# A change to a kernel

A Trainium2 kernel in raw Bass. Each change is traced through the code before it is run; then its result is given, and at the end why.

## The inputs

From the reference program:

~~~python
kernel_name = 'mk_conv_preact_d4_conv_nhwc64_r2_331e58'
~~~

The reference program's inputs, by name, type and shape:

~~~text
x: float32 [8, 128, 128, 32]
L0_conv_w1: float32 [32, 4]
L0_conv_wg: float32 [4, 32, 32]
L0_conv_w2: float32 [32, 4]
L1_conv_kernel: float32 [4, 4]
L2_conv_W_qk: float32 [288, 32]
L2_conv_b_qk: float32 [288]
L2_conv_temperature: float32 [4]
L3_conv_W1: float32 [32, 9]
L3_conv_b1: float32 [9]
L3_conv_gamma: float32 [32]
L3_conv_beta: float32 [32]
~~~

## The kernel

This version passes the check below. Parts that the changes do not touch are left out, as marked.

~~~python
import numpy as np
import concourse.bass as bass
from concourse import mybir
from contextlib import ExitStack
P = 128
B, H, W, C = 8, 128, 128, 32
G = P // C
NS = B // G
PIX = W * H
MULTI = 4
HEADS, WS = 4, 8
CK = C // HEADS
NWIN = W // WS
N = WS * WS
TAPS = 4
OW, OH = 5, 13
PW, PH = OW + TAPS - 1, OH + TAPS - 1
STRIPS = -(-W // OW)
PATCHES = -(-H // OH)
HPAD = OH * PATCHES + TAPS - 1
LAST_W = W - OW * (STRIPS - 1)
COLS = 96
# ... lines 23 to 28 stand in the diff
    ("keep", 2 * P), ("wq", HEADS * N), ("bq", (NWIN // 2) * P), ("w9", COLS), ("b9", G * K9),
    ("shift", 3 * P), ("mean8", P), ("w1", MULTI), ("gamma", 1), ("beta", 1), ("gn_eps", 1), ("bn_eps", 1),
    ("root", 1), ("minus", 1),
]
AT, _n = {}, 0
for _name, _size in FIELDS:
# ... lines 35 to 37 left out
def build(nc, x, consts, choose, out):
# ... lines 39 to 41 left out
    ds = bass.ds
    ctx = ExitStack()
    with ctx:
        def sb(name, cols):
            return ctx.enter_context(nc.sbuf_tensor(name, [P, cols], fp32))
        def sem(name):
            return ctx.enter_context(nc.semaphore(name))
        X = sb("X", NS * PIX)
        cst = sb("cst", NCONST)
        ST = sb("ST", NS * 4 * H)
        MW = NWIN * NWIN * (C + 1)
        work = sb("work", MW + 7168)
        stats = sb("stats", 64 * 6)
        mv = sb("mv", 2)
        co = sb("co", 16)
        l0s = sb("l0s", 2 * MULTI)
        vall = sb("vall", 4 * NS)
        bns = sb("bns", 16)
        ps = ctx.enter_context(nc.psum_tensor("ps", [P, 8, BANK], fp32))
        X3 = X[:, :].rearrange("p (w h) -> p w h", h=H)
        X5 = X[:, :].rearrange("p (b w h) -> p b w h", w=W // 4, h=H)
        X4 = X[:, :].rearrange("p (j w h) -> p j w h", w=NWIN, h=H)
        def c(name, rows=slice(0, P)):
            a, n = AT[name]
            return cst[rows, a:a + n]
        ident = c("ident")
# ... lines 68 to 71 left out
        rstd, nmr, minus_mean = co[:, 0:1], co[:, 1:2], co[:, 2:3]
        ve = co[:, 3:4]
        def columns(s, w):
            return X5[:, ds(s * 4, 4), ds(w, 1), :].rearrange("p b o h -> p (b o) h")
        def rows4(v):
            return v.rearrange("p (b h) -> p b h", b=4)
        def part(at, shape):
            n = int(np.prod(shape))
            v = work[:, at:at + n]
            names = "abcdef"[:len(shape)]
            pat = "p (" + " ".join(names) + ") -> p " + " ".join(names)
            return v.rearrange(pat, **{k: s for k, s in zip(names[1:], shape[1:])}), at + n
        LOADS, LW = 4, 8
        stage, _e = part(0, [LOADS, G, LW * C])
# ... lines 86 to 92 stand in the diff
        xw, _e = part(_e, [RING, 4, P])
        kh, _e = part(_e, [RING, 4, G, P])
        mh, _e = part(_e0, [RING, NWIN, G, C])
        sums, _ = part(_e, [8, P])
        xs, _ = part(_e0, [NWIN, HEADS, NWIN])
# ... lines 98 to 120 stand in the diff
        s_wk = sem("wk_scaled")
        s_stage = sem("stage_ended")
        s_passed = sem("wait_passed")
        s_load = [sem(f"chunk_loaded{u}") for u in range(LOADS)]
        s_lined = sem("chunk_lined_up")
        s_in = sem("bank_transposed")
        s_inst = sem("bank_measured")
        s_bank = sem("bank_copied")
        s_aggr = sem("moments_ready")
        s_pool = sem("pool_step")
        s_y = sem("y_ready")
        s_zp = sem("z_summed")
        s_zs = rsem("z_ready", "act")
        s_w2 = rsem("w2_summed", "pe")
        s_x1 = rsem("x1_written", "dve")
        s_strip = sem("strip_ready")
        s_zero = sem("buffers_zeroed")
        s_pt = sem("patches_transposed")
        s_pc = rsem("patches_copied", "act")
        s_cv = sem("half_filtered")
        s_x2 = rsem("x2_written", "dve")
        s_xn = sem("windows_normalised")
        s_wt = sem("windows_projected")
        s_xw = rsem("xw_ready", "act")
        s_kh = rsem("kh_ready", "dve")
        s_m = rsem("m_summed", "pe")
        s_mc = rsem("m_copied", "act")
        s_sp = sem("sums_projected")
        s_st = sem("sums_step")
        s_mh = sem("mh_ready")
        s_r = sem("r_summed")
        s_rc = rsem("r_copied", "act")
# ... lines 153 to 174 stand in the diff
        def alone(eng):
            eng.sem_inc(s_passed, 1)
        def stage_end(eng, s, k):
            eng.drain().then_inc(s_stage, 1)
# ... lines 179 to 186 stand in the diff
        @block.sync
        def _(sp):
            sp.dma_start(cst[:, :], consts[:, :]).then_inc(s_const, 16)
            with sp.Fori(0, NS) as s:
                def load(n, u):
                    sp.dma_start(stage[:, u, :, :],
                                 x[ds(s * G, G), :, ds(n * LW, LW), :].rearrange("g h w c -> h g (w c)")
# ... lines 194 to 196 left out
                with sp.Fori(1, W // LW // LOADS) as i:
                    for u in range(LOADS):
                        sp.wait_ge(s_lined, s * 16 + i * 4 + (u - 3))
                        alone(sp)
                        load(i * LOADS + u, u)
                for k in range(STAGES):
                    if k == 5:
                        sp.dma_start(sel[:, :, :], choose[:, :, :]).then_inc(s_sel, 16)
                    stage_end(sp, s, k)
# ... lines 206 to 212 stand in the diff
                            sp.dma_start(o, ob[:, u, g, :, :, :].rearrange("p b w c -> p b (w c)")).then_inc(s_out[u], 16)
            for u in range(RING):
                sp.wait_ge(s_out[u], NS * 4 * 64 + 64)
        @block.tensor
        def _(pe):
            start_rings(pe, "pe")
            pe.sem_inc(s_in, 2 * RING)
            pe.sem_inc(s_cv, 2 * RING)
            pe.sem_inc(s_r, 2 * RING)
            pe.wait_ge(s_const, 16)
            with pe.Fori(0, NS) as s:
                with pe.Fori(0, W // LW // LOADS) as i:
                    for u in range(LOADS):
                        pe.wait_ge(s_lined, s * 16 + i * 4 + (u + 1))
                        for b in range(2):
                            pe.wait_ge(s_bank, s * 32 + i * 8 + (2 * u + b + 1))
                            for w in range(4):
                                last = pe.transpose(ps[:, 2 * u + b, w * H:(w + 1) * H],
                                                    lined[:, u % 2, 4 * b + w, :, :].rearrange("p g c -> p (g c)"), ident)
                            last.then_inc(s_in, 1)
                stage_end(pe, s, 0)
                def wg_sum(i, q):
# ... lines 235 to 237 left out
                    pe.wait_ge(s_zs, slot(s * 64 + i * 8 + q))
                    for jj in range(2):
                        for m in range(MULTI):
                            last = pe.matmul(ps[C * m:C * m + C, 2 * (q % 2) + jj, :], wg[:, 2 * jp + jj, m, :],
                                             yb[:, un, m, BANK * hh:BANK * hh + BANK], start=True, stop=True)
                    last.then_inc(s_zp, 1)
                def w2_sum(i, q):
                    jp, hh = q % 2, (q // 2) % 2
                    pe.wait_ge(s_zs, after(s * 64 + i * 8 + q))
                    if jp == 0:
                        pe.wait_ge(s_x1, slot(s * 32 + i * 4 + q // 2))
                    for jj in range(2):
                        j = 2 * jp + jj
                        last = pe.matmul(ps[C * j:C * j + C, 4 + hh, :], c("w2"), zb[:, q % 2, jj, :],
                                         start=True, stop=True)
                    last.then_inc(s_w2, 1)
# ... lines 254 to 257 left out
                with pe.Fori(1, 8) as i:
                    for q in range(8):
                        wg_sum(i, q)
                        w2_sum(i, q - 1)
                w2_sum(7, 7)
                stage_end(pe, s, 1)
                def to_patches(t, u):
# ... lines 265 to 271 stand in the diff
                def filtered(t, u):
                    pe.wait_ge(s_pc, after(s * STRIPS + t))
                    for hf in range(2):
# ... lines 275 to 290 stand in the diff
                    if hf == 0:
                        pe.wait_ge(s_xn, s * 16 + w1 + 1)
                    pe.wait_ge(s_xw, slot(nn))
                    pe.wait_ge(s_kh, slot(nn))
                    for what, bank in ((ident, 0), (c("wk"), 2)):
                        for pp in range(4):
                            h1 = 2 * (4 * hf + pp)
                            px = xn[:, xu, h1:h1 + 2, :, :].rearrange("p h j i -> p (h j i)")
                            o = ps[:, bank + hf, pp * P:pp * P + P]
                            if bank == 0:
                                pe.transpose(o, px, what)
                            else:
                                last = pe.matmul(o, px, what, start=True, stop=True)
                    last.then_inc(s_wt, 1)
                def m_sum(n, u):
                    nn = s * 32 + n
                    pe.wait_ge(s_xw, after(nn))
                    pe.wait_ge(s_kh, after(nn))
                    pe.wait_ge(s_mc, slot(nn))
                    for pp in range(4):
                        for g in range(G):
                            last = pe.matmul(ps[C * g:C * g + C, 4 + u, pp * P:pp * P + P],
                                             xw[:, u, pp, C * g:C * g + C], kh[:, u, pp, g, :],
                                             start=True, stop=True)
                    last.then_inc(s_m, 1)
# ... lines 316 to 331 left out
                for pr in range(NWIN // 2):
                    v = xs[:, 2 * pr:2 * pr + 2, :, :].rearrange("p a b c -> p (a b c)")
                    last = pe.matmul(ps[:, 6 + pr // 4, (pr % 4) * P:(pr % 4) * P + P], v, c("wk"), start=True, stop=True)
                last.then_inc(s_sp, 1)
                stage_end(pe, s, 3)
                def r_sum(w1, n, mu, hf):
# ... lines 338 to 340 left out
                    pe.wait_ge(s_rc, slot(nn))
# ... lines 342 to 344 left out
                    for hp in range(2):
                        for hd in range(HEADS):
                            mvg = mh[:, mu, 8 * hf + hp:8 * hf + hp + 7:2, :, hd * CK:hd * CK + CK]
                            o = ps[N * hp:N * hp + N, hf, :].rearrange("p (q g d) -> p q g d", q=4, g=G)
                            last = pe.matmul(o[:, :, :, hd * CK:hd * CK + CK], wq[:, hd, :], mvg,
                                             start=False, stop=(hd == HEADS - 1))
                    last.then_inc(s_r, 1)
                def r_back(n, u):
                    nn = s * 32 + n
                    pe.wait_ge(s_rc, after(nn))
                    pe.wait_ge(s_x3, slot(nn))
                    for q in range(4):
                        last = pe.transpose(ps[:, 2 + u, q * P:q * P + P], rs[:, u, q, :], ident)
                    last.then_inc(s_xt, 1)
# ... lines 359 to 361 left out
                with pe.Fori(0, 7) as i:
# ... lines 363 to 365 left out
                        r_back(w1 * 2 - 1, 1)
                        r_sum(w1, w1 * 2 + 1, 1 - u, 1)
                        r_back(w1 * 2, 0)
                r_sum(15, 30, 1, 0)
                r_back(29, 1)
                r_sum(15, 31, 1, 1)
# ... lines 372 to 380 stand in the diff
                            last = pe.matmul(ps[:, u, w * COLS:w * COLS + COLS], xc[:, u, w * H:w * H + H], c("w9"),
                                             start=True, stop=True)
                        last.then_inc(s_tp, 1)
                stage_end(pe, s, 5)
                for k in range(K9):
                    ki, kj = divmod(k, 3)
                    mvg = T[:, 2 - kj:2 - kj + W, :].rearrange("p w (g k) -> p w g k", k=K9)[:, :, :, k]
                    last = pe.matmul(ps[:, 7, :], shift[:, ki, :], mvg, start=(k == 0), stop=(k == K9 - 1))
                last.then_inc(s_sm, 1)
                pe.wait_ge(s_ss, s + 1)
                for b in range(4):
                    last = pe.transpose(ps[:, 6, b * H:b * H + H], s_rows[:, b * P:b * P + P], ident)
                last.then_inc(s_sm, 1)
                stage_end(pe, s, 6)
# ... lines 395 to 424 stand in the diff
            act.sem_inc(s_bank, 8)
            act.sem_inc(s_out[0], 64)
            act.sem_inc(s_out[1], 64)
            with act.Fori(0, NS) as s:
                with act.Fori(0, 4) as i:
                    for b in range(8):
                        act.wait_ge(s_inst, s * 32 + i * 8 + b + 1)
                        act.activation(X[:, ds(s * PIX + i * 8 * BANK + b * BANK, BANK)], ps[:, b, :], ACT.Copy
                                       ).then_inc(s_bank, 1)
                stage_end(act, s, 0)
                def gelu_y(n, u, m):
                    o = act.activation(yb[:, u, m, :], X[:, ds(s * PIX + n * 1024, 1024)], ACT.Gelu,
                                       scale=l0s[:, m:m + 1], bias=l0s[:, MULTI + m:MULTI + m + 1])
                    if m == MULTI - 1:
                        o.then_inc(s_y, 1)
                def gelu_z(i, q):
                    nn = s * 64 + i * 8 + q
                    act.wait_ge(s_zp, nn + 1)
                    act.wait_ge(s_w2, slot(nn))
# ... lines 444 to 446 left out
                def gates(i, last=False):
                    for un in range(2):
                        nxt = not (last and un == 1)
# ... lines 450 to 460 left out
                with act.Fori(0, STRIPS // 2) as i:
                    for u in range(2):
# ... lines 463 to 465 left out
                        act.activation(patch[:, u, :, :].rearrange("p a b -> p (a b)"),
                                       ps[:, 3 * u:3 * u + 3, :].rearrange("p a b -> p (a b)")[:, 0:PATCHES * P],
                                       ACT.Copy).then_inc(s_pc, 1)
                stage_end(act, s, 2)
                def copy_xw(n, u):
                    nn = s * 32 + n
                    act.wait_ge(s_wt, nn + 1)
                    act.wait_ge(s_m, slot(nn))
                    act.activation(xw[:, u, :, :].rearrange("p a b -> p (a b)"), ps[:, u, :], ACT.Copy
                                   ).then_inc(s_xw, 1)
                def copy_m(n, u):
                    nn = s * 32 + n
                    act.wait_ge(s_m, after(nn))
                    src = ps[:, 4 + u, :].rearrange("p (a b) -> p a b", b=N)[:, :, 0:C + 1]
                    dst = work[:, ds(n * (8 * (C + 1)), 8 * (C + 1))].rearrange("p (a b) -> p a b", b=C + 1)
                    act.activation(dst, src, ACT.Copy).then_inc(s_mc, 1)
# ... lines 482 to 490 left out
                def spread_m(w1, u):
                    act.wait_ge(s_r, s * 32 + w1 * 2 + 2)
                    for g in range(G):
                        src = work[C * g:C * g + C, ds(w1 * (NWIN * (C + 1)), NWIN * (C + 1))
                                   ].rearrange("p (a b) -> p a b", b=C + 1)[:, :, 0:C]
                        last = act.activation(mh[C * g:C * g + C, u, :, g, :], src, ACT.Copy)
                    last.then_inc(s_mh, 1)
                def copy_r(n, u):
                    nn = s * 32 + n
                    act.wait_ge(s_r, after(nn) + RING)
                    act.wait_ge(s_xt, slot(nn))
                    act.activation(rs[:, u, :, :].rearrange("p a b -> p (a b)"), ps[:, u, :], ACT.Copy
# ... lines 503 to 505 left out
                with act.Fori(0, 7) as i:
                    for u in range(2):
                        w1 = i * 2 + u
                        spread_m(w1 + 1, 1 - u)
                        copy_r(w1 * 2, 0)
                        copy_r(w1 * 2 + 1, 1)
                spread_m(15, 1)
# ... lines 513 to 548 stand in the diff
            start_rings(dve, "dve")
            dve.wait_ge(s_const, 16)
            dve.tensor_tensor(c("wk"), c("wk"), c("temp"), ALU.mult)
            dve.tensor_tensor(c("bk"), c("bk"), c("temp"), ALU.mult).then_inc(s_wk, 1)
            dve.wait_ge(s_wk, 1)
            with dve.Fori(0, NS) as s:
                def measure(i, u):
                    for b in range(2 * u, 2 * u + 2):
                        dve.wait_ge(s_in, after(s * 32 + i * 8 + b) + RING)
                        dve.bn_stats(stats[:, ds(i * 48 + 6 * b, 6)], ps[:, b, :]).then_inc(s_inst, 1)
                def moments(n):
                    dve.drain()
                    dve.bn_aggr(mv[:, :], stats[:, 0:6 * n]).then_inc(s_aggr, 1)
                with dve.Fori(0, 4) as i:
                    for u in range(LOADS):
                        dve.wait_ge(s_load[u], s * 64 + i * 16 + 16)
                        dve.wait_ge(s_in, s * 32 + i * 8 + (2 * u + 2))
                        dve.tensor_copy(lined[:, u % 2, :, :, :],
                                        stage[:, u, :, :].rearrange("p g (w c) -> p w g c", c=C)).then_inc(s_lined, 1)
                        if u:
                            measure(i, u - 1)
# ... lines 570 to 584 stand in the diff
                    o = strip[:, u, 1:1 + H, lo:hi].rearrange("p h w -> p w h")
                    dve.tensor_scalar(o, X3[:, ds(s * W + t * OW + (lo - 1), hi - lo), :], rstd, nmr,
                                      ALU.mult, ALU.add).then_inc(s_strip, 1)
                half = OH * PATCHES // 2
                def add_filtered(t, u, ow):
                    nn = s * (2 * STRIPS) + t * 2
                    w0 = s * W + t * OW
                    for hf in range(2):
                        dve.wait_ge(s_cv, after(nn + hf) + RING)
                        rows = ((0, 5),) if hf == 0 else ((0, 4), (4, 5))
                        for k0, k1 in rows:
                            h0 = hf * half + k0 * OH
                            nk, nh = k1 - k0, min(OH, H - h0)
                            src = ps[:, 6 + hf, 0:5 * COLS].rearrange("p (k n) -> p k n", n=COLS)[:, k0:k1, 0:ow * OH]
                            src = src.rearrange("p k (w h) -> p w k h", h=OH)[:, :, :, 0:nh]
# ... lines 600 to 623 stand in the diff
                    dve.tensor_scalar(xn[:, u, :, :, :].rearrange("p h j i -> p j i h"),
                                      X4[:, ds(s * 8, 8), ds(w1, 1), :].rearrange("p j a (i h) -> p (j a) i h", i=WS),
                                      rstd, nmr, ALU.mult, ALU.add).then_inc(s_xn, 1)
                def keys(n, u):
                    nn = s * 32 + n
                    dve.wait_ge(s_wt, nn + 1)
                    dve.wait_ge(s_m, slot(nn))
                    for hp in range(2):
                        rows = slice(N * hp, N * hp + N)
                        k_in = ps[rows, 2 + u, :].rearrange("p (a g d) -> p a g d", a=4, g=G)
                        bias = c("bk", rows).rearrange("p (o g d) -> p o g d", o=1, g=G).broadcast_to([N, 4, G, C])
                        o = kh[rows, u, :, :, N * hp:N * hp + C]
                        last = dve.tensor_tensor(o, k_in, bias, ALU.add)
                    last.then_inc(s_kh, 1)
# ... lines 638 to 640 left out
                with dve.Fori(0, 7) as i:
# ... lines 642 to 648 left out
                dve.wait_ge(s_mc, after(s * 32 + 31))
                dve.tensor_copy(xs[:, :, :, :], mall[:, :, :, C:C + 1].rearrange("p a b o -> p a o b"
# ... lines 651 to 653 left out
                dve.scalar_tensor_tensor(
                    sums, c("bk").rearrange("p (o n) -> p o n", o=1).broadcast_to([P, 8, P]), float(N),
                    ps[:, 6:8, :].rearrange("p a (b n) -> p (a b) n", n=P), ALU.mult, ALU.add).then_inc(s_st, 1)
                dve.wait_ge(s_st, s * 2 + 2)
                for par in range(2):
                    keep = c("keep")[:, par * P:par * P + P].rearrange("p (o n) -> p o n", o=1).broadcast_to([P, 8, P])
# ... lines 660 to 682 stand in the diff
                dve.drain()
                dve.memset(T[:, 0:2, :], 0.0)
                dve.memset(T[:, W:W + 2, :], 0.0)
                stage_end(dve, s, 5)
                dve.wait_ge(s_sm, s * 2 + 1)
                dve.tensor_copy(s_rows[:, :], ps[:, 7, :]).then_inc(s_ss, 1)
# ... lines 689 to 703 stand in the diff
                dve.tensor_copy(vall[:, ds(s * 4 + 2, 1)], rstd)
                dve.tensor_copy(vall[:, ds(s * 4 + 3, 1)], minus_mean)
                stage_end(dve, s, 8)
            dve.wait_ge(s_g, 3)
            va = vall[:, :].rearrange("p (s k) -> p k s", k=4)
            steps = [3]
            def step(ins):
# ... lines 711 to 755 stand in the diff
            pool.wait_ge(s_const, 16)
            PS = 18
            with pool.Fori(0, NS) as s:
                cnt = [0]
                def step(ins):
                    cnt[0] += 1
                    ins.then_inc(s_pool, 1)
                    pool.wait_ge(s_pool, s * PS + cnt[0])
                    alone(pool)
                def coefficients(k):
                    pool.wait_ge(s_aggr, s * 5 + k + 1)
                    step(pool.tensor_tensor(ve, mv[:, 1:2], c("gn_eps"), ALU.add))
                    step(pool.tensor_tensor(rstd, ve, c("root"), ALU.pow))
                    step(pool.tensor_tensor(minus_mean, mv[:, 0:1], c("minus"), ALU.mult))
                    step(pool.tensor_tensor(nmr, minus_mean, rstd, ALU.mult))
                coefficients(0)
                step(pool.tensor_tensor(l0s[:, 0:MULTI], c("w1"), rstd.broadcast_to([P, MULTI]), ALU.mult))
                step(pool.tensor_tensor(l0s[:, MULTI:2 * MULTI], c("w1"), nmr.broadcast_to([P, MULTI]), ALU.mult))
# ... lines 774 to 776 left out
                pool.memset(strip[:, :, :, :], 0.0).then_inc(s_zero, 1)
# ... lines 778 to 781 left out
                for hp in range(2):
                    last = pool.memset(kh[N * hp:N * hp + N, :, :, :, N * hp + C:N * hp + C + 1], 1.0)
                last.then_inc(s_zero, 1)
# ... lines 785 to 787 left out
                assert cnt[0] == PS
# ... lines 789 to 793 left out
            va = vall[:, :].rearrange("p (s k) -> p k s", k=4)
            pool.tensor_tensor(bns[:, 0:2], va[:, 0, :], va[:, 2, :], ALU.mult).then_inc(s_g, 1)
            pool.tensor_tensor(bns[:, 2:4], va[:, 1, :], va[:, 2, :], ALU.mult)
            pool.drain()
            pool.tensor_tensor(bns[:, 2:4], bns[:, 2:4], va[:, 2, :], ALU.mult).then_inc(s_g, 1)
            pool.wait_ge(s_g, 9)
            pool.tensor_tensor(bns[:, 10:11], bns[:, 9:10], c("bn_eps"), ALU.add).then_inc(s_g, 1)
# ... lines 801 to 815 stand in the diff
        at, n = AT[name]
        t[:, at:at + n] = np.asarray(a, np.float32).reshape(P, n)
    put("ident", np.eye(P))
    a = np.zeros((G, C, G, MULTI, C), np.float32)
    for j in range(G):
        a[j, :, j] = wg.transpose(2, 0, 1)
    put("wg", a)
    a = np.zeros((MULTI, C, C), np.float32)
    for m in range(MULTI):
        a[m, range(C), range(C)] = w2[:, m]
    put("w2", a)
    a = np.zeros((PH, PW, COLS), np.float32)
    for w in range(OW):
        for h in range(OH):
            a[h:h + TAPS, w:w + TAPS, w * OH + h] = fir
    put("fir", a)
    a = np.zeros((G, C, G, C), np.float32)
    for g in range(G):
        a[g, :, g] = W_qk[N * HEADS:].T
# ... lines 835 to 860 left out
    put("mean8", np.tile(np.eye(C), (G, G)) / B)
# ... lines 862 to 867 left out
def kernel(x, L0_conv_w1, L0_conv_wg, L0_conv_w2, L1_conv_kernel, L2_conv_W_qk, L2_conv_b_qk, L2_conv_temperature,
# ... lines 869 to 880 left out
    ins = [nc.dram_tensor(k, a.shape, mybir.dt.float32, kind="ExternalInput").ap() for k, a in arrays.items()]
# ... lines 882 to 884 left out
~~~

## The check

Each version is built for the chip and then run in the instruction-level simulator with its race detector on. The run must end, and the outputs must be finite and agree with the reference within bounds. A version can fail by a data race, a semaphore race, a deadlock, NaN or inf, wrong values, a read of memory that it has not written, or a refusal by the build. The simulator fills memory that was never written with NaN and refuses most reads of bytes that still belong to an earlier tile. The race detector takes semaphore waits and drains, with what follows from them, as order. Queue order serves between TensorE's matmuls and transposes, except in the row-tile case below; on another engine it does not order a compute instruction's write after an earlier compute instruction's read, whatever the distance. It also counts as data races, when nothing orders them, two engines on one PSUM bank and 32-partition quadrant, reads included; two matmuls from different row tiles of one tiling mode into one bank and quadrant; and two Pool instructions in which different Q7 cores both read or both write the same 16 partitions, the cores being counted from each operand's start partition. A wait on an engine's compute instruction covers its earlier compute instructions. Most reads of SBUF or PSUM bytes last written under another tensor's name are refused, padding included.

## Change 1, to the kernel above

~~~diff
--- before.py
+++ after.py
@@ -23,6 +23,8 @@
 K9 = 9
 BANK = 512
 RING = 2
+DEEP = 4
+ROWS = 8
 GN_EPS, BN_EPS, LEAKY = 1e-5, 1e-3, 0.3
 FIELDS = [
     ("ident", P), ("wg", MULTI * G * C), ("w2", C), ("fir", COLS), ("wk", P), ("temp", P), ("bk", P),
@@ -86,7 +88,7 @@
         lined, _ = part(_e, [RING, LW, G, C])
         yb, _e = part(0, [RING, MULTI, 1024])
         zb, _ = part(_e, [RING, 2, BANK])
-        strip, _e = part(0, [RING, HPAD, PW])
+        strip, _e = part(0, [DEEP, HPAD, PW])
         patch, _ = part(_e, [RING, PATCHES, P])
         mall, _e0 = part(0, [NWIN, NWIN, C + 1])
         xn, _e = part(_e0, [RING, NWIN, WS, WS])
@@ -98,23 +100,20 @@
         rs, _e = part(_e, [RING, 4, P])
         sT, _e = part(_e, [NWIN, P])
         T, _e = part(0, [W + 2, G * K9])
-        xc, _e = part(_e, [RING, BANK])
+        xc, _e = part(_e, [DEEP, BANK])
         s_rows, _e = part(_e, [W * G])
         sel, _e = part(_e, [W // 4, P])
-        vb, _e = part(_e, [RING, BANK])
-        assert 4 * RING * BANK + RING * G * 4 * 4 * C + 4096 <= MW + 7168
-        ob, _o = part(_e, [RING, G, 4, 4, C])
-        yv, _o = part(0, [RING, BANK])
-        lv, _o = part(_o, [RING, BANK])
-        ov, _o = part(_o, [RING, BANK])
-        assert _o <= 5704
+        vb, _ = part(_e, [DEEP, BANK])
+        row, _o = part(0, [ROWS, BANK])
+        assert _o <= (W + 2) * G * K9
+        ob, _ = part(_e, [RING, G, 4, 4, C])
         ring_sems = {}
-        def rsem(name, owner):
+        def rsem(name, owner, ring=RING):
             s = sem(name)
-            ring_sems.setdefault(owner, []).append(s)
+            ring_sems.setdefault(owner, []).append((s, ring))
             return s
-        def after(n):
-            return n + 1 + RING
+        def after(n, ring=RING):
+            return n + 1 + ring
         def slot(n):
             return n + 1
         s_const = sem("consts_loaded")
@@ -153,22 +152,21 @@
         s_xt = rsem("r_transposed", "pe")
         s_x3 = rsem("x3_written", "dve")
         s_xc = sem("x3n_ready")
-        s_tp = rsem("t_projected", "pe")
-        s_td = rsem("t_stored", "dve")
+        s_tp = rsem("t_projected", "pe", DEEP)
+        s_td = rsem("t_stored", "dve", DEEP)
         s_sm = sem("s_summed")
         s_ss = sem("s_stored")
         s_sel = sem("sel_loaded")
-        s_sc = rsem("s_spread", "pe")
-        s_v = rsem("v_ready", "dve")
+        s_sc = sem("s_spread")
+        s_v = rsem("v_ready", "dve", DEEP)
         s_g = sem("bn_step")
-        s_fc = rsem("out_s_spread", "pe")
-        s_fv = rsem("out_v_ready", "dve")
-        s_fy = rsem("out_y_ready", "act")
-        s_fl = rsem("out_l_ready", "dve")
-        s_fo = rsem("out_sum_ready", "pool")
-        s_ft = rsem("out_transposed", "pe")
-        s_fe = rsem("out_chunk_ready", "act")
-        s_cur = sem("coefficients_chosen")
+        s_fc = sem("out_s_spread")
+        s_fv = rsem("out_v_ready", "dve", DEEP)
+        s_fy = sem("out_y_ready")
+        s_fl = sem("out_l_ready")
+        s_fo = sem("out_sum_ready")
+        s_ft = rsem("out_transposed", "pe", ROWS)
+        s_fe = rsem("out_chunk_ready", "act", DEEP)
         s_out = [sem(f"chunk_stored{u}") for u in range(RING)]
         STAGES = 9
         ENG = 5
@@ -179,8 +177,8 @@
             eng.wait_ge(s_stage, s * (STAGES * ENG) + (k + 1) * ENG)
             alone(eng)
         def start_rings(eng, owner):
-            for s in ring_sems.get(owner, []):
-                eng.sem_inc(s, RING)
+            for s, ring in ring_sems.get(owner, []):
+                eng.sem_inc(s, ring)
         def spread_s(s, n, bank):
             return nc.tensor.matmul(ps[:, bank, :], sel[:, n, :], ST[:, ds(s * (4 * H), 4 * H)], start=True, stop=True)
         block = ctx.enter_context(nc.Block())
@@ -206,7 +204,7 @@
             with sp.Fori(0, NS) as s:
                 with sp.Fori(0, 4) as i:
                     for u in range(RING):
-                        sp.wait_ge(s_fe, after(s * 32 + i * 8 + (4 * u + 3)))
+                        sp.wait_ge(s_fe, after(s * 32 + i * 8 + (4 * u + 3), DEEP))
                         for g in range(G):
                             o = out.rearrange("i h (b w) c -> h i b (w c)", b=4)
                             o = o[:, ds(s * G + g, 1), :, ds(i * (8 * C) + 4 * C * u, 4 * C)].rearrange("h a b w -> h (a b) w")
@@ -265,7 +263,7 @@
                     pe.wait_ge(s_strip, s * STRIPS + t + 1)
                     pe.wait_ge(s_pc, slot(s * STRIPS + t))
                     for k in range(PATCHES):
-                        at = 3 * BANK * u + k * P
+                        at = 3 * BANK * (u % 2) + k * P
                         last = pe.transpose(ps[:, at // BANK, at % BANK:at % BANK + P],
                                             strip[:, u, OH * k:OH * k + PH, :].rearrange("p h w -> p (h w)"), ident)
                     last.then_inc(s_pt, 1)
@@ -275,16 +273,17 @@
                         pe.wait_ge(s_x2, slot(s * (2 * STRIPS) + t * 2 + hf))
                         for k in range(PATCHES // 2):
                             last = pe.matmul(ps[:, 6 + hf, COLS * k:COLS * k + COLS],
-                                             patch[:, u, hf * (PATCHES // 2) + k, :], c("fir"), start=True, stop=True)
+                                             patch[:, u % 2, hf * (PATCHES // 2) + k, :], c("fir"), start=True, stop=True)
                         last.then_inc(s_cv, 1)
                 to_patches(0, 0)
-                with pe.Fori(0, STRIPS // 2 - 1) as i:
-                    for u in range(2):
-                        to_patches(i * 2 + (u + 1), 1 - u)
-                        filtered(i * 2 + u, u)
-                to_patches(STRIPS - 1, 1)
-                filtered(STRIPS - 2, 0)
-                filtered(STRIPS - 1, 1)
+                with pe.Fori(0, STRIPS // DEEP) as i:
+                    for u in range(DEEP):
+                        to_patches(i * DEEP + (u + 1), (u + 1) % DEEP)
+                        filtered(i * DEEP + u, u)
+                for t in range(STRIPS // DEEP * DEEP, STRIPS):
+                    if t + 1 < STRIPS:
+                        to_patches(t + 1, (t + 1) % DEEP)
+                    filtered(t, t % DEEP)
                 stage_end(pe, s, 2)
                 def project(w1, n, xu, hf):
                     nn = s * 32 + n
@@ -372,9 +371,9 @@
                 r_back(30, 0)
                 r_back(31, 1)
                 stage_end(pe, s, 4)
-                with pe.Fori(0, 16) as i:
-                    for u in range(2):
-                        nn = s * 32 + i * 2 + u
+                with pe.Fori(0, 8) as i:
+                    for u in range(DEEP):
+                        nn = s * 32 + i * DEEP + u
                         pe.wait_ge(s_xc, nn + 1)
                         pe.wait_ge(s_td, slot(nn))
                         for w in range(4):
@@ -395,30 +394,31 @@
                 pe.wait_ge(s_sel, s * 16 + 16)
                 for n in range(32):
                     pe.wait_ge(s_v, slot(s * 32 + n))
-                    spread_s(s, n, n % 2).then_inc(s_sc, 1)
+                    spread_s(s, n, n % DEEP).then_inc(s_sc, 1)
                 stage_end(pe, s, 7)
                 stage_end(pe, s, 8)
             pe.wait_ge(s_g, 2)
-            pe.matmul(ps[:, 0, 0:NS], c("mean8"), bns[:, 0:2], start=True, stop=True).then_inc(s_g, 1)
+            pe.matmul(ps[:, DEEP, 0:NS], c("mean8"), bns[:, 0:2], start=True, stop=True).then_inc(s_g, 1)
             pe.wait_ge(s_g, 7)
-            pe.matmul(ps[:, 1, 0:NS], c("mean8"), bns[:, 4:6], start=True, stop=True).then_inc(s_g, 1)
+            pe.matmul(ps[:, DEEP + 1, 0:NS], c("mean8"), bns[:, 4:6], start=True, stop=True).then_inc(s_g, 1)
             with pe.Fori(0, NS) as s:
-                def out_t(n, u):
+                def out_s(n):
+                    pe.wait_ge(s_fv, slot(s * 32 + n))
+                    spread_s(s, n, n % DEEP).then_inc(s_fc, 1)
+                def out_t(n):
                     nn = s * 32 + n
-                    pe.wait_ge(s_fo, after(nn))
+                    pe.wait_ge(s_fo, nn + 1)
                     pe.wait_ge(s_fe, slot(nn))
                     for w in range(4):
-                        last = pe.transpose(ps[:, 4 + u, w * P:w * P + P], ov[:, u, w * H:w * H + H], ident)
+                        last = pe.transpose(ps[:, DEEP + n % DEEP, w * P:w * P + P], row[:, n % ROWS, w * H:w * H + H],
+                                            ident)
                     last.then_inc(s_ft, 1)
-                def out_s(n, u):
-                    nn = s * 32 + n
-                    pe.wait_ge(s_fv, slot(nn))
-                    spread_s(s, n, 2 + u).then_inc(s_fc, 1)
-                out_s(0, 0)
-                for n in range(31):
-                    out_s(n + 1, 1 - n % 2)
-                    out_t(n, n % 2)
-                out_t(31, 1)
+                for n in range(DEEP + 1):
+                    out_s(n)
+                for n in range(32):
+                    if n + DEEP + 1 < 32:
+                        out_s(n + DEEP + 1)
+                    out_t(n)
         @block.scalar
         def _(act):
             start_rings(act, "act")
@@ -513,36 +513,36 @@
                 for n in range(28, 32):
                     copy_r(n, n % 2)
                 stage_end(act, s, 4)
-                with act.Fori(0, 16) as i:
-                    for u in range(2):
-                        nn = s * 32 + i * 2 + u
+                with act.Fori(0, 8) as i:
+                    for u in range(DEEP):
+                        nn = s * 32 + i * DEEP + u
                         act.wait_ge(s_tp, slot(nn))
-                        act.activation(xc[:, u, :], X[:, ds(s * PIX + i * 2 * BANK + u * BANK, BANK)], ACT.Identity,
+                        act.activation(xc[:, u, :], X[:, ds(s * PIX + i * (DEEP * BANK) + u * BANK, BANK)], ACT.Identity,
                                        scale=rstd, bias=nmr).then_inc(s_xc, 1)
                 for k in range(5, STAGES):
                     stage_end(act, s, k)
-            with act.Fori(0, NS) as s:
+            for s in range(NS):
                 def norm(n, u):
-                    nn = s * 32 + n
-                    act.wait_ge(s_fv, after(nn))
-                    act.wait_ge(s_fl, slot(nn))
-                    act.activation(yv[:, u, :], vb[:, u, :], ACT.Identity, scale=co[:, 8:9], bias=co[:, 9:10]
-                                   ).then_inc(s_fy, 1)
+                    act.wait_ge(s_fv, after(s * 32 + n, DEEP))
+                    act.activation(row[:, u, :], row[:, u, :], ACT.Identity, scale=bns[:, 12 + s:13 + s],
+                                   bias=bns[:, 15:16]).then_inc(s_fy, 1)
                 def lay(n, j, k, i):
-                    act.wait_ge(s_ft, after(s * 32 + n))
+                    act.wait_ge(s_ft, after(s * 32 + n, ROWS))
                     if j == 0:
                         act.wait_ge(s_out[k], s * 256 + i * 64 + 64)
                     o = ob[:, k, :, :, j, :].rearrange("p g b c -> p b g c")
-                    act.activation(o, ps[:, 4 + j % 2, :].rearrange("p (b g c) -> p b g c", b=4, g=G), ACT.Copy
+                    act.activation(o, ps[:, DEEP + j, :].rearrange("p (b g c) -> p b g c", b=4, g=G), ACT.Copy
                                    ).then_inc(s_fe, 1)
-                norm(0, 0)
+                LEAD = 4
+                for n in range(LEAD):
+                    norm(n, n)
                 with act.Fori(0, 3) as i:
                     for j in range(8):
-                        norm(i * 8 + (j + 1), (j + 1) % 2)
+                        norm(i * 8 + (j + LEAD), (j + LEAD) % ROWS)
                         lay(i * 8 + j, j % 4, j // 4, i)
                 for j in range(8):
-                    if j < 7:
-                        norm(25 + j, (j + 1) % 2)
+                    if j + LEAD < 8:
+                        norm(24 + j + LEAD, j + LEAD)
                     lay(24 + j, j % 4, j // 4, 3)
         @block.vector
         def _(dve):
@@ -570,15 +570,19 @@
                     measure(i, LOADS - 1)
                 moments(32)
                 stage_end(dve, s, 0)
-                with dve.Fori(0, 16) as i:
-                    for u in range(2):
-                        nn = s * 32 + i * 2 + u
-                        dve.wait_ge(s_w2, after(nn * 2 + 1))
-                        v = X[:, ds(s * PIX + i * 2 * BANK + u * BANK, BANK)]
-                        dve.tensor_tensor(v, v, ps[:, 4 + u, :], ALU.add).then_inc(s_x1, 1)
-                        dve.wait_ge(s_x1, after(nn))
+                with dve.Fori(0, 8) as i:
+                    def bank(u):
+                        return X[:, ds(s * PIX + i * (4 * BANK) + u * BANK, BANK)]
+                    def measure_x1(u):
+                        dve.wait_ge(s_x1, after(s * 32 + i * 4 + u))
                         alone(dve)
-                        dve.bn_stats(stats[:, ds(i * 12 + 6 * u, 6)], v)
+                        dve.bn_stats(stats[:, ds(i * 24 + 6 * u, 6)], bank(u))
+                    for u in range(4):
+                        dve.wait_ge(s_w2, after((s * 32 + i * 4 + u) * 2 + 1))
+                        dve.tensor_tensor(bank(u), bank(u), ps[:, 4 + u % 2, :], ALU.add).then_inc(s_x1, 1)
+                        if u:
+                            measure_x1(u - 1)
+                    measure_x1(3)
                 moments(32)
                 stage_end(dve, s, 1)
                 def norm_strip(t, u, lo, hi):
@@ -600,24 +604,32 @@
                             v = X3[:, ds(w0, ow), h0:h0 + nk * nh].rearrange("p w (k h) -> p w k h", h=nh)
                             last = dve.tensor_tensor(v, v, src, ALU.add)
                         last.then_inc(s_x2, 1)
-                    dve.wait_ge(s_x2, after(nn + 1))
+                def measure_x2(t, ow):
+                    w0 = s * W + t * OW
+                    dve.wait_ge(s_x2, after((s * STRIPS + t) * 2 + 1))
                     alone(dve)
                     for hf, (a, b) in enumerate(((0, half), (half, H))):
                         dve.bn_stats(stats[:, ds(t * 12 + 6 * hf, 6)], X3[:, ds(w0, ow), a:b])
                 dve.wait_ge(s_zero, s * 3 + 1)
                 norm_strip(0, 0, 1, PW)
-                norm_strip(1, 1, 0, PW)
-                with dve.Fori(0, STRIPS // 2 - 2) as i:
-                    for u in range(2):
-                        add_filtered(i * 2 + u, u, OW)
-                        norm_strip(i * 2 + (u + 2), u, 0, PW)
-                add_filtered(STRIPS - 4, 0, OW)
-                norm_strip(STRIPS - 2, 0, 0, PW)
-                add_filtered(STRIPS - 3, 1, OW)
-                dve.memset(strip[:, 1, 1:1 + H, LAST_W + 1:PW], 0.0)
-                norm_strip(STRIPS - 1, 1, 0, LAST_W + 1)
-                add_filtered(STRIPS - 2, 0, OW)
-                add_filtered(STRIPS - 1, 1, LAST_W)
+                for t in range(1, DEEP - 1):
+                    norm_strip(t, t, 0, PW)
+                peeled = (STRIPS - DEEP) // DEEP * DEEP
+                with dve.Fori(0, peeled // DEEP) as i:
+                    for u in range(DEEP):
+                        add_filtered(i * DEEP + u, u, OW)
+                        norm_strip(i * DEEP + (u + DEEP - 1), (u + DEEP - 1) % DEEP, 0, PW)
+                        measure_x2(i * DEEP + u, OW)
+                for t in range(peeled, STRIPS):
+                    ow = OW if t < STRIPS - 1 else LAST_W
+                    add_filtered(t, t % DEEP, ow)
+                    nxt = t + DEEP - 1
+                    if nxt < STRIPS - 1:
+                        norm_strip(nxt, nxt % DEEP, 0, PW)
+                    if nxt == STRIPS - 1:
+                        dve.memset(strip[:, nxt % DEEP, 1:1 + H, LAST_W + 1:PW], 0.0)
+                        norm_strip(nxt, nxt % DEEP, 0, LAST_W + 1)
+                    measure_x2(t, ow)
                 moments(2 * STRIPS)
                 stage_end(dve, s, 2)
                 def norm_windows(w1, u):
@@ -660,23 +672,29 @@
                     dve.tensor_tensor(sT[:, par:NWIN:2, :], sums, keep, ALU.mult)
                 stage_end(dve, s, 3)
                 with dve.Fori(0, 16) as i:
+                    def half_windows(hf):
+                        return X3[:, ds(s * W + i * WS, WS), 64 * hf:64 * hf + 64]
+                    def measure_x3(hf):
+                        dve.wait_ge(s_x3, after(s * 32 + i * 2 + hf))
+                        alone(dve)
+                        dve.bn_stats(stats[:, ds(i * 12 + 6 * hf, 6)], half_windows(hf))
                     for hf in range(2):
                         nn = s * 32 + i * 2 + hf
                         dve.wait_ge(s_xt, after(nn))
-                        v = X3[:, ds(s * W + i * WS, WS), 64 * hf:64 * hf + 64]
+                        v = half_windows(hf)
                         src = ps[:, 2 + hf, :].rearrange("p (q j i) -> p j q i", j=WS, i=WS)
                         v4 = v.rearrange("p j (q i) -> p j q i", i=WS)
                         dve.tensor_tensor(v4, v4, src, ALU.add).then_inc(s_x3, 1)
-                        dve.wait_ge(s_x3, after(nn))
-                        alone(dve)
-                        dve.bn_stats(stats[:, ds(i * 12 + 6 * hf, 6)], v)
+                        if hf:
+                            measure_x3(0)
+                    measure_x3(1)
                 moments(32)
                 stage_end(dve, s, 4)
-                with dve.Fori(0, 16) as i:
-                    for u in range(2):
-                        nn = s * 32 + i * 2 + u
-                        dve.wait_ge(s_tp, after(nn))
-                        o = T[:, ds(i * 8 + 4 * u + 1, 4), :]
+                with dve.Fori(0, 8) as i:
+                    for u in range(DEEP):
+                        nn = s * 32 + i * DEEP + u
+                        dve.wait_ge(s_tp, after(nn, DEEP))
+                        o = T[:, ds(i * (4 * DEEP) + 4 * u + 1, 4), :]
                         bias = c("b9").rearrange("p (o n) -> p o n", o=1).broadcast_to([P, 4, G * K9])
                         src = ps[:, u, 0:4 * COLS].rearrange("p (w n) -> p w n", n=COLS)[:, :, 0:G * K9]
                         dve.tensor_tensor(o, src, bias, ALU.add).then_inc(s_td, 1)
@@ -689,15 +707,18 @@
                 dve.wait_ge(s_sm, s * 2 + 2)
                 dve.tensor_copy(ST[:, ds(s * (4 * H), 4 * H)], ps[:, 6, :])
                 stage_end(dve, s, 6)
-                with dve.Fori(0, 16) as i:
-                    for u in range(2):
-                        nn = s * 32 + i * 2 + u
-                        dve.wait_ge(s_sc, after(nn))
-                        dve.scalar_tensor_tensor(rows4(vb[:, u, :]), columns(s, i * 2 + u), minus_mean, rows4(ps[:, u, :]),
-                                                 ALU.add, ALU.mult).then_inc(s_v, 1)
-                        dve.wait_ge(s_v, after(nn))
+                with dve.Fori(0, 8) as i:
+                    def measure_v(u):
+                        dve.wait_ge(s_v, after(s * 32 + i * DEEP + u, DEEP))
                         alone(dve)
-                        dve.bn_stats(stats[:, ds(i * 12 + 6 * u, 6)], vb[:, u, :])
+                        dve.bn_stats(stats[:, ds(i * (6 * DEEP) + 6 * u, 6)], vb[:, u, :])
+                    for u in range(DEEP):
+                        dve.wait_ge(s_sc, s * 32 + i * DEEP + (u + 1))
+                        dve.scalar_tensor_tensor(rows4(vb[:, u, :]), columns(s, i * DEEP + u), minus_mean,
+                                                 rows4(ps[:, u, :]), ALU.add, ALU.mult).then_inc(s_v, 1)
+                        if u:
+                            measure_v(u - 1)
+                    measure_v(DEEP - 1)
                 moments(32)
                 stage_end(dve, s, 7)
                 dve.tensor_copy(vall[:, ds(s * 4, 2)], mv[:, :])
@@ -711,45 +732,39 @@
                 ins.then_inc(s_g, 1)
                 steps[0] += 1
                 dve.wait_ge(s_g, steps[0])
-            step(dve.tensor_reduce(bns[:, 8:9], ps[:, 0, 0:NS], mybir.AxisListType.X, ALU.add))
+            step(dve.tensor_reduce(bns[:, 8:9], ps[:, DEEP, 0:NS], mybir.AxisListType.X, ALU.add))
             step(dve.tensor_scalar(bns[:, 4:6], bns[:, 0:2], bns[:, 8:9], None, ALU.subtract))
             step(dve.tensor_tensor(bns[:, 4:6], bns[:, 4:6], bns[:, 4:6], ALU.mult))
             dve.tensor_tensor(bns[:, 4:6], bns[:, 4:6], bns[:, 2:4], ALU.add).then_inc(s_g, 1)
             dve.wait_ge(s_g, 8)
             steps[0] = 8
-            step(dve.tensor_reduce(bns[:, 9:10], ps[:, 1, 0:NS], mybir.AxisListType.X, ALU.add))
+            step(dve.tensor_reduce(bns[:, 9:10], ps[:, DEEP + 1, 0:NS], mybir.AxisListType.X, ALU.add))
             dve.wait_ge(s_g, 11)
             steps[0] = 11
             step(dve.tensor_tensor(bns[:, 11:12], bns[:, 10:11], c("gamma"), ALU.mult))
             step(dve.tensor_tensor(bns[:, 12:14], va[:, 2, :], bns[:, 11:12].broadcast_to([P, 2]), ALU.mult))
             step(dve.tensor_tensor(bns[:, 14:15], bns[:, 8:9], bns[:, 11:12], ALU.mult))
             step(dve.tensor_tensor(bns[:, 15:16], c("beta"), bns[:, 14:15], ALU.subtract))
-            with dve.Fori(0, NS) as s:
-                dve.wait_ge(s_fy, s * 32 + RING)
-                dve.tensor_copy(co[:, 8:9], bns[:, ds(s + 12, 1)])
-                dve.tensor_copy(co[:, 9:10], bns[:, 15:16])
-                dve.tensor_copy(co[:, 10:11], vall[:, ds(s * 4 + 3, 1)]).then_inc(s_cur, 1)
-                dve.wait_ge(s_cur, s + 1)
+            for s in range(NS):
                 def scaled(n, u):
-                    nn = s * 32 + n
-                    dve.wait_ge(s_fc, after(nn))
-                    dve.wait_ge(s_fy, slot(nn))
-                    dve.scalar_tensor_tensor(rows4(vb[:, u, :]), columns(s, n), co[:, 10:11], rows4(ps[:, 2 + u, :]),
-                                             ALU.add, ALU.mult).then_inc(s_fv, 1)
+                    dve.wait_ge(s_fc, n + (s * 32 + 1))
+                    dve.wait_ge(s_ft, slot(n + s * 32))
+                    dve.scalar_tensor_tensor(rows4(row[:, u, :]), columns(s, n), vall[:, 4 * s + 3:4 * s + 4],
+                                             rows4(ps[:, u % DEEP, :]), ALU.add, ALU.mult).then_inc(s_fv, 1)
                 def leaky(n, u):
-                    nn = s * 32 + n
-                    dve.wait_ge(s_fy, after(nn))
-                    dve.wait_ge(s_fo, slot(nn))
-                    dve.scalar_tensor_tensor(lv[:, u, :], yv[:, u, :], LEAKY, yv[:, u, :], ALU.mult, ALU.max
+                    dve.wait_ge(s_fy, n + (s * 32 + 1))
+                    dve.scalar_tensor_tensor(row[:, u, :], row[:, u, :], LEAKY, row[:, u, :], ALU.mult, ALU.max
                                              ).then_inc(s_fl, 1)
                 scaled(0, 0)
-                with dve.Fori(0, 15) as i:
-                    for u in range(2):
-                        scaled(i * 2 + (u + 1), 1 - u)
-                        leaky(i * 2 + u, u)
-                scaled(31, 1)
-                leaky(30, 0)
-                leaky(31, 1)
+                scaled(1, 1)
+                with dve.Fori(0, 32 // ROWS - 1) as i:
+                    for u in range(ROWS):
+                        scaled(i * ROWS + (u + 2), (u + 2) % ROWS)
+                        leaky(i * ROWS + u, u)
+                for n in range(32 - ROWS, 32):
+                    if n + 2 < 32:
+                        scaled(n + 2, (n + 2) % ROWS)
+                    leaky(n, n % ROWS)
         @block.gpsimd
         def _(pool):
             start_rings(pool, "pool")
@@ -801,15 +816,12 @@
             pool.wait_ge(s_g, 10)
             pool.tensor_tensor(bns[:, 10:11], bns[:, 10:11], c("root"), ALU.pow).then_inc(s_g, 1)
             with pool.Fori(0, NS) as s:
-                def total(n, u):
-                    nn = s * 32 + n
-                    pool.wait_ge(s_fl, after(nn))
-                    pool.wait_ge(s_ft, slot(nn))
-                    pool.tensor_tensor(rows4(ov[:, u, :]), columns(s, n), rows4(lv[:, u, :]), ALU.add
-                                       ).then_inc(s_fo, 1)
-                with pool.Fori(0, 16) as i:
-                    for u in range(2):
-                        total(i * 2 + u, u)
+                with pool.Fori(0, 32 // ROWS) as i:
+                    for u in range(ROWS):
+                        n = i * ROWS + u
+                        pool.wait_ge(s_fl, s * 32 + i * ROWS + (u + 1))
+                        pool.tensor_tensor(rows4(row[:, u, :]), columns(s, n), rows4(row[:, u, :]), ALU.add
+                                           ).then_inc(s_fo, 1)
 def constants(w1, wg, w2, fir, W_qk, b_qk, temperature, W9, b9, gamma, beta):
     t = np.zeros((P, NCONST), np.float32)
     def put(name, a):
~~~

### Trace

1. The hunks, in order.
- Constants: `DEEP = 4`, `ROWS = 8`.
- Layout of `work`: `strip`, `xc` and `vb` get 4 slots. `row` has 8 slots and replaces `yv`, `lv` and `ov`. `ob` now starts where `vb` starts.
- `rsem` and `after` take a ring size. `s_tp`, `s_td`, `s_v`, `s_fv`, `s_fe` use 4 and `s_ft` uses 8. `s_sc`, `s_fc`, `s_fy`, `s_fl`, `s_fo` become plain. `s_cur` goes.
- Sync: the `s_fe` offset.
- Tensor: patch loop by 4; projection over banks 0..3; spread over banks 0..3; mean matmuls in banks 4 and 5; output spread in banks 0..3, transposes in 4..7.
- Scalar: `xc` by 4; `norm` in place on `row`, 4 ahead of `lay`.
- Vector: `bn_stats` delayed in stages 1, 2, 4 and 7; strips 3 ahead; output steps in place.
- Pool: the final sum in place.

2. Do the buffers fit and stay apart? `work` has 8448 + 7168 = 15616 columns.
- STRIPS = 26, PATCHES = 10, HPAD = 133, PW = 8. `strip` takes 4256 and `patch` ends at 6816.
- `T` ends at 130*36 = 4680, `xc` at 6728, `s_rows` at 7240, `sel` at 11336, `vb` at 13384, `ob` at 15432.
- `row` is 4096, inside the dead `T`. `sel`, which `out_s` still reads, lies between `row` and `ob`.
- `ob` covers `vb`, whose last readers are the stage 7 `bn_stats`, behind the stage 8 drains. All are views of one tensor, so the tensor name stays the same. The layout holds.

3. Stage 1. `bank(u)` at `i * (4 * BANK) + u * BANK`, `i` 0..7, covers 32 banks, and the PSUM bank `4 + u % 2` has the parity of the old loop. `measure_x1(u)` waits `after(n)` = n+3 on a semaphore starting at 2, so sum n has landed. Columns `i * 24 + 6 * u` end at 192. Later sums write other X banks. Stage 4 likewise: `measure_x3(0)` waits for its own add before reading. Both close.

4. Stage 2 trips. `peeled` = 22//4*4 = 20.
- Prologue strips 0, 1, 2; loop t = 0..19 writes strips 3..22; the tail t = 20, 21, 22 writes 23, 24 and the last strip 25 into slot 1, with columns 4..7 cleared.
- Tensor runs i = 0..5: t = 0..23, patches up to 24; the tail does 25.
- `3 * BANK * (u % 2)` keeps the parity of t, as `patch[:, u % 2` does.

5. Is a strip slot overwritten while it is being transposed? Strip t+3 goes into the slot of strip t-1 after `add_filtered(t)` has waited `s_cv` for t. Tensor issues the transposes of t-1 before that, so the wait covers them.

Does X change before a strip reads it? Strip t reads columns 5t-1..5t+6 and filter t writes 5t..5t+4. When strip t+3 is read, columns from 5t+14 are still original.

The reverse hazard is a filter write after a strip read on the same engine. `filtered(t)` follows `to_patches(t + 1)`, which waits `s_strip` for t+1, so the `s_cv` wait orders the write. The pad rows are zero in all 4 slots from `pool.memset(strip[:, :, :, :], 0.0)`, under the printed wait `s_zero`.

6. Stage 5. Writing `xc` for nn waits `s_tp` >= nn+1 with start 4, so projection nn-4 is done. `s_td` does the same for the bank. Vector waits nn+5, which is projection nn. The last store is at T row 112+12+1 = 125, four rows to 128. The `sel` DMA follows the stage 4 barrier and is disjoint from `xc`. It closes.

7. Stage 7: a `vb` write after a `bn_stats` read on Vector is not ordered by the queue. The order is v0 v1 m0 v2 m1 v3 m2 m3, v4 v5 m4 v6.
- v4 reuses slot 0: m0 precedes v2, and m1 waited for v2, covering m0.
- v5 reuses slot 1: m1 precedes v3, and m2 waited for v3.
- v6 reuses slot 2: m4 waits v4, which follows m2 and m3. v7 is covered by the same wait.

The spread bank n%4 is rewritten after `s_v` >= n+1, that is product n-4. The suspicion closes.

8. Mean matmuls. They write banks 4 and 5, and Vector reduces from the same banks. The early `out_s` fills banks 0..3, so Tensor does not meet those reads in one bank, the conflict the Trainium skill's PSUM page describes. `out_t(0)`, the next writer of bank 4, waits for Pool's sum, which follows Vector's reduces through `s_fv`, `s_fy` and `s_fl`.

9. Output chain on `row[n % 8]`.
- `scaled` increments `s_fv`; `norm` waits n+5 with start 4; `leaky` waits `s_fy` n+1; Pool waits `s_fl` n+1; `out_t` waits `s_fo` n+1. Each in-place step is ordered behind the one before.
- Reuse: `scaled(n)` waits `s_ft` >= n+1 with start 8, so transpose n-8 is done. At s = 1, n = 0 it waits 33, that is 25 transposes, up to number 24.
- Banks 4..7: `out_t(n)` waits `lay(n-4)` by `s_fe` starting at 4. `lay` waits n+9 with start 8 and reads `DEEP + j`, j = n%4.
- Sync waits 4u+3+5 for the fourth chunk. The `s_out` arithmetic is unchanged.

10. Scalars. `bns[:, 12 + s:13 + s]` and `bns[:, 15:16]` are written in `step` calls that Vector waits on before `scaled(0)`, and `norm` waits on `scaled`. `vall[:, 4 * s + 3:4 * s + 4]` is the minus mean, drained at stage 8. No user of `co[:, 8:11]` is left in the printed code.

11. Is there a cycle?
- Tensor primes spreads 0..4; spread 4 needs `scaled(0)`, which needs only spread 0.
- Vector issues 0, 1, then `scaled(n + 2)`, `leaky(n)`. `leaky(0)` needs `norm(0)`, first on Scalar.
- Scalar needs `norm(4)` before `lay(0)`: `scaled(4)` follows `leaky(1)`, which needs `norm(1)`. Spread 4 is already issued.
- Middle, n = 12: `norm(16)` needs `scaled(16)`, so spread 16, issued after `out_t(10)`. That needs `leaky(10)` and `lay(6)`, both earlier.
- End: `norm(31)` is at j = 3; lays 28..31 need no further norm. At s = 1 spread 36 needs only `scaled(32)`, and spread 32 follows `out_t(31)`, which needs `lay(27)`. No cycle appears.

12. Operands. Pool touches SBUF only. Scalar and Vector read 4-byte PSUM, and all Vector SBUF pairs start at partition 0. `s * 32 + n` on Scalar now adds a Python integer to a loop expression from the left, a form that has to be accepted by the builder; nothing printed shows it refused.

13. No fault is found. The riskiest new access is the rewrite of `vb` slots after delayed statistics, closed by `dve.wait_ge(s_v, after(s * 32 + i * DEEP + u, DEEP))` in the next measurement. Next is in-place `row`, closed by `dve.wait_ge(s_ft, slot(n + s * 32))`. The forecast is a pass.

Verdict before the run: it passes the check (chance of passing: 84 in 100).

### Result

The version passed the check.

## Why change 1 passed

A near version failed with a data race:

~~~text
PsumBankConflict: PSUM bank conflict (core 0): DVE READ(ps) and the earlier PE WRITE(ps) both use PSUM bank 1, partitions 0-31, and nothing orders them: the earlier instruction is PE instruction #5502 and engine DVE is only synchronized with PE instructions through #5500.
Prior Instruction I-1744 :  PE Matmult wait:S[out_v_ready]>=R[PE_tmp_1741] out=[dt.float32@ps_set+512:[[4096, 128], [1, 512]]] in=[dt.float32@ST_set:R[PE_tmp_1738][[1024, 128], [1, 512]], dt.float32@work_set+7368:[[15616, 128], [1, 128]]] start_tensor_calc=True stop_tensor_calc=True tile_size=(128, 128) tile_position=(0, 0)  update:S[out_s_spread]++1
[cut]
~~~

From that version to this one:

~~~diff
--- before.py
+++ after.py
@@ -399,7 +399,7 @@
                 stage_end(pe, s, 8)
             pe.wait_ge(s_g, 2)
-            pe.matmul(ps[:, 0, 0:NS], c("mean8"), bns[:, 0:2], start=True, stop=True).then_inc(s_g, 1)
+            pe.matmul(ps[:, DEEP, 0:NS], c("mean8"), bns[:, 0:2], start=True, stop=True).then_inc(s_g, 1)
             pe.wait_ge(s_g, 7)
-            pe.matmul(ps[:, 1, 0:NS], c("mean8"), bns[:, 4:6], start=True, stop=True).then_inc(s_g, 1)
+            pe.matmul(ps[:, DEEP + 1, 0:NS], c("mean8"), bns[:, 4:6], start=True, stop=True).then_inc(s_g, 1)
             with pe.Fori(0, NS) as s:
                 def out_s(n):
@@ -733,5 +733,5 @@
                 steps[0] += 1
                 dve.wait_ge(s_g, steps[0])
-            step(dve.tensor_reduce(bns[:, 8:9], ps[:, 0, 0:NS], mybir.AxisListType.X, ALU.add))
+            step(dve.tensor_reduce(bns[:, 8:9], ps[:, DEEP, 0:NS], mybir.AxisListType.X, ALU.add))
             step(dve.tensor_scalar(bns[:, 4:6], bns[:, 0:2], bns[:, 8:9], None, ALU.subtract))
             step(dve.tensor_tensor(bns[:, 4:6], bns[:, 4:6], bns[:, 4:6], ALU.mult))
@@ -739,5 +739,5 @@
             dve.wait_ge(s_g, 8)
             steps[0] = 8
-            step(dve.tensor_reduce(bns[:, 9:10], ps[:, 1, 0:NS], mybir.AxisListType.X, ALU.add))
+            step(dve.tensor_reduce(bns[:, 9:10], ps[:, DEEP + 1, 0:NS], mybir.AxisListType.X, ALU.add))
             dve.wait_ge(s_g, 11)
             steps[0] = 11
~~~

The easiest place to break is the seam between the batch-norm constants and the output loop. After its last mean matmul Tensor runs straight into `for n in range(DEEP + 1): out_s(n)`. With `s_fv` started at 4, spreads 0 to 3 pass `pe.wait_ge(s_fv, slot(s * 32 + n))` at once and write banks 0 to 3 while Vector may still be reducing.

The near version kept the means in banks 0 and 1. Its message shows this: a spread (`update:S[out_s_spread]++1`, waiting on `out_v_ready`) writes bank 1, and a Vector read of `ps` in bank 1 is ordered only through an earlier Tensor instruction. The read is likely `tensor_reduce(bns[:, 9:10], ps[:, 1, 0:NS], ...)`, the line that differs on that bank.

Here the means use `ps[:, DEEP, 0:NS]` and `ps[:, DEEP + 1, 0:NS]`, banks 4 and 5. Their next writers are `out_t(0)` and `out_t(1)`, held by `pe.wait_ge(s_fo, nn + 1)`; that count follows Vector's `scaled`, issued after both reduces were waited for by `step`.

The deciding rule is the check's, and the PSUM page agrees: two engines may not meet unordered in one bank and quadrant. Before the change the spreads used `2 + u`, banks 2 and 3, clear of means in 0 and 1.

On a chip. No chip run of this version is shown, and a pass in the simulator leaves that open.

The trace in hindsight. Step 8 decided it: it names banks 4 and 5, the early spreads in 0 to 3, and the `s_fo` chain. Step 13 ranks the `vb` rewrite and `row` as riskiest and leaves out this seam, where the near version failed.

Step 7 names two wrong waits. `measure_v(u)` waits for product u, so m1 waits for v1 and m2 for v2, not for v2 and v3. m0, which precedes v2, is covered by the wait in m2, and m1, which precedes v3, by the wait in m3. Both come before v4, so the conclusion stands. Step 13's "in the next measurement" slips in the same way: for m0, m1 and m2 the covering wait is in the measurement after the next.

Step 12 left open whether the builder takes `s * 32 + n` on Scalar; in `norm` both are plain Python integers at the lead calls, and the run settles the loop form.

To carry over. When a ring of PSUM banks is widened and its first writes pass on pre-loaded credits, check which banks the preceding section still reads on another engine, since those credits order nothing against it.
